# A change to a kernel

A Trainium2 kernel in Tile for eight cores. Each change is traced through the code before it is run; then its result is given, and at the end why.

## The inputs

From the reference program:

~~~python
kernel_name = 'mk_prb_d1_jaxref_r8_4b669b'
~~~

The reference program's inputs, by name, type and shape, before any split over the cores:

~~~text
L0_attn_x: bfloat16 [16, 512, 128]
L0_attn_W_qkv: bfloat16 [128, 3072]
L0_attn_b_qkv: bfloat16 [3072]
L0_attn_W_out: bfloat16 [1024, 128]
L0_attn_b_out: bfloat16 [128]
L0_ffn_wqkv: bfloat16 [2, 128, 1536]
L0_ffn_q_scale: bfloat16 [2, 64]
L0_ffn_k_scale: bfloat16 [2, 64]
L0_ffn_wo: bfloat16 [2, 512, 128]
L0_ffn_ln_g: bfloat16 [2, 128]
L0_ffn_ln_b: bfloat16 [2, 128]
L0_ffn_w1: bfloat16 [2, 128, 682]
L0_ffn_b1: bfloat16 [2, 682]
L0_ffn_w2: bfloat16 [2, 341, 128]
L0_ffn_b2: bfloat16 [2, 128]
~~~

## The kernel

This version passes the check below.

~~~python
import numpy as np
import ml_dtypes
import concourse.bass as bass
from concourse import mybir
BF = mybir.dt.bfloat16
F32 = mybir.dt.float32
ACT = mybir.ActivationFunctionType
ALU = mybir.AluOpType
def input_shard_spec():
    return {"L0_attn_x": (("core_a", "core_b", "hbm"), None, None)}
def _tables():
    D, n, win = 64, 512, 64
    half = np.arange(0, D, 2, dtype=np.float64)
    inv = 1.0 / 10000.0 ** (half / D)
    t = np.arange(n, dtype=np.float64)
    fr = t[:, None] * inv[None, :]
    fr = np.concatenate([fr, fr], -1)
    base = (half + 0.4 * D) / (1.4 * D)
    sc = base[None, :] ** ((t - n // 2) / float(win // 2))[:, None]
    sc = np.concatenate([sc, sc], -1)
    sign = np.where(np.arange(D) < D // 2, -1.0, 1.0)[None, :]
    cos, sin = np.cos(fr), np.sin(fr) * sign
    tabs = [cos * sc, sin * sc, cos / sc, sin / sc]
    out = np.stack([np.concatenate([a.T, a.T], 0) for a in tabs], 1)
    return np.ascontiguousarray(out.astype(np.float32)).astype(ml_dtypes.bfloat16)
def _consts():
    ident = np.eye(128)
    cent = np.eye(128) - 1.0 / 128
    mean = np.full((128, 128), 1.0 / 128)
    sel = np.zeros((128, 4, 128))
    for hp in range(4):
        sel[:64, hp, 2 * hp] = 1
        sel[64:, hp, 2 * hp + 1] = 1
    lm = np.zeros((128, 8, 64))
    p, q = np.arange(128)[:, None], np.arange(64)[None, :]
    bad = np.where(p < 64, q > p, q < p - 64)
    lm[:] = np.where(bad, -30000.0, 0.0)[:, None, :]
    lm[:64, 0, :] = -30000.0
    out = np.concatenate([ident, cent, mean, sel.reshape(128, 512), lm.reshape(128, 512)], 1)
    return np.ascontiguousarray(out.astype(np.float32)).astype(ml_dtypes.bfloat16)
def kernel(tc, ins, outs):
    nc = tc.nc
    V, A, G, P, S = nc.vector, nc.scalar, nc.gpsimd, nc.tensor, nc.sync
    x_d = ins["L0_attn_x"]
    out_d = outs[0]
    tab_d = nc.inline_tensor(_tables(), name="rot_tables")
    con_d = nc.inline_tensor(_consts(), name="consts")
    from contextlib import ExitStack
    with ExitStack() as es:
        es.enter_context(nc.allow_non_contiguous_dma("layouts"))
        es.enter_context(nc.allow_low_precision("bf16"))
        cp = es.enter_context(tc.tile_pool(name="const", bufs=1))
        wk = es.enter_context(tc.tile_pool(name="work", bufs=2))
        ps = es.enter_context(tc.tile_pool(name="psum", bufs=1, space=bass.MemoryType.PSUM))
        dp = es.enter_context(tc.tile_pool(name="dram", bufs=1, space=bass.MemoryType.DRAM))
        def ct(shape, name, dt=BF):
            return cp.tile(shape, dt, name=name)
        x_sb = ct([128, 8, 128], "x_sb")
        con = ct([128, 11 * 128], "con")
        ident, cent, meanm = con[:, 0:128], con[:, 128:256], con[:, 256:384]
        sel = con[:, 384:896].rearrange("p (h m) -> p h m", h=4)
        lmask = con[:, 896:1408]
        wf = [ct([128, 1536], f"wqkv{l}") for l in range(2)]
        wqkv = ct([128, 3072], "wqkv_m")
        scr = ct([4, 4, 32], "scr")
        tab = wk.tile([128, 4, 512], BF, name="tab", tag="oT", bufs=2)
        vrow = ct([15, 128], "vrow")
        qrow = ct([8, 128], "qrow")
        b1r = ct([2, 682], "b1r")
        wo = [ct([128, 4, 128], f"wo{l}") for l in range(2)]
        w1 = [ct([128, 682], f"w1_{l}") for l in range(2)]
        FB = [(0, 114), (114, 114), (228, 113)]
        w2 = [ct([114, 3, 128], f"w2_{l}") for l in range(2)]
        wout = ct([128, 8, 128], "wout")
        def load_x(b):
            S.dma_start(out=x_sb[:, 4 * b:4 * b + 4, :], in_=x_d[b, :, :].rearrange("(p k) c -> p k c", k=4))
        def load_ffn(l):
            S.dma_start(out=wo[l][:], in_=ins["L0_ffn_wo"][l, :, :].rearrange("(h p) c -> p h c", p=128))
            S.dma_start(out=w1[l][:], in_=ins["L0_ffn_w1"][l, :, :])
            S.dma_start(out=w2[l][:, 0:2, :], in_=ins["L0_ffn_w2"][l, 0:228, :].rearrange("(j p) c -> p j c", p=114))
            S.dma_start(out=w2[l][0:113, 2, :], in_=ins["L0_ffn_w2"][l, 228:341, :])
        G.dma_start(out=vrow[0:8, :], in_=ins["L0_attn_b_qkv"][2048:3072].rearrange("(h p) -> h p", p=128))
        G.dma_start(out=vrow[8:9, :], in_=ins["L0_attn_b_out"][:].rearrange("(o p) -> o p", o=1))
        G.dma_start(out=vrow[9:11, :], in_=ins["L0_ffn_ln_g"][:, :])
        G.dma_start(out=vrow[11:13, :], in_=ins["L0_ffn_ln_b"][:, :])
        G.dma_start(out=vrow[13:15, :], in_=ins["L0_ffn_b2"][:, :])
        load_x(0)
        S.dma_start(out=con[:, 0:128], in_=con_d[:, 0:128])
        load_x(1)
        S.dma_start(out=scr[0:2, 0:2, :], in_=ins["L0_ffn_q_scale"][:, :].rearrange("l (t d) -> l t d", t=2))
        S.dma_start(out=scr[2:4, 0:2, :], in_=ins["L0_ffn_k_scale"][:, :].rearrange("l (t d) -> l t d", t=2))
        S.dma_start(out=qrow[:], in_=ins["L0_attn_b_qkv"][0:1024].rearrange("(h p) -> h p", p=128))
        S.dma_start(out=wf[0][:], in_=ins["L0_ffn_wqkv"][0, :, :])
        S.dma_start(out=tab[:], in_=tab_d[:, :, :])
        S.dma_start(out=wqkv[:, 0:2048], in_=ins["L0_attn_W_qkv"][:, 0:2048])
        S.dma_start(out=wqkv[:, 2048:], in_=ins["L0_attn_W_qkv"][:, 2048:])
        S.dma_start(out=con[:, 128:], in_=con_d[:, 128:])
        load_ffn(0)
        S.dma_start(out=b1r[:], in_=ins["L0_ffn_b1"][:, :])
        S.dma_start(out=wf[1][:], in_=ins["L0_ffn_wqkv"][1, :, :])
        S.dma_start(out=wout[:], in_=ins["L0_attn_W_out"][:, :].rearrange("(h p) c -> p h c", p=128))
        load_ffn(1)
        eps = ct([128, 1], "eps", F32)
        V.memset(eps[:], 1e-5)
        def prep_scales():
            rep = ct([4, 2, 2, 2, 32], "screp")
            for hf in range(2):
                V.tensor_copy(out=rep[:, 0, hf, :, :], in_=scr[:, 0:2, :])
                V.tensor_copy(out=rep[:, 1, hf, 0, :], in_=scr[:, 1, :])
                V.tensor_copy(out=rep[:, 1, hf, 1, :], in_=scr[:, 0, :])
            sp_ = ps.tile([128, 2, 4], F32, name="scp", tag="m", bufs=4)
            for q in range(2):
                P.matmul(sp_[:, q, :], rep[:, q, :, :, :].rearrange("p h t d -> p (h t d)"), ident[0:4, 0:4],
                         start=True, stop=True)
            V.tensor_copy(out=scf[:], in_=sp_[:])
            prep_tab(0)
        scf = ct([128, 2, 4], "scf", F32)
        def prep_tab(l, eng=V):
            t = ct([128, 4, 512], f"ltab{l}")
            for i in range(4):
                col = 2 * (i // 2) + l
                eng.tensor_scalar(out=t[:, i, :], in0=tab[:, i, :], scalar1=scf[:, i % 2, col:col + 1], scalar2=None, op0=ALU.mult)
            ltab.append(t)
        ltab = []
        wrot = []
        def prep_wrot(l, eng):
            wr = ct([128, 1024], f"wrot{l}")
            sv = wf[l][:, 0:1024].rearrange("p (h t d) -> p h t d", t=2, d=32)
            dv = wr[:, :].rearrange("p (h t d) -> p h t d", t=2, d=32)
            eng.tensor_copy(out=dv[:, :, 0, :], in_=sv[:, :, 1, :])
            eng.tensor_copy(out=dv[:, :, 1, :], in_=sv[:, :, 0, :])
            wrot.append(wr)
        fvec = ct([128, 15], "fvec", F32)
        vecb = ct([128, 15], "vecb")
        qvec = ct([128, 8], "qvec", F32)
        obias = ct([128, 1], "obias", F32)
        b1f = [ct([114, 6], f"b1f{l}", F32) for l in range(2)]
        def prep_qvec():
            vp = ps.tile([128, 8], BF, name="vecq", tag="m", bufs=4)
            P.transpose(vp[:], qrow[:, :], ident[0:8, 0:8])
            V.tensor_copy(out=qvec[:], in_=vp[:])
        def prep_vecs():
            vp = ps.tile([128, 16], BF, name="vecp", tag="m", bufs=4)
            P.transpose(vp[:, 0:15], vrow[:, :], ident[0:15, 0:15])
            V.tensor_copy(out=fvec[:], in_=vp[:, 0:15])
            V.tensor_copy(out=vecb[:], in_=vp[:, 0:15])
        def prep_mlp(l):
            bp1 = ps.tile([114, 6, 2], F32, name="b1p", tag="m", bufs=4)
            for j, (o, n) in enumerate(FB):
                for g in range(2):
                    c = slice(g * 341 + o, g * 341 + o + n)
                    P.matmul(bp1[0:n, 2 * j + g, 0:1], w1[l][:, c], vecb[:, 11 + l:12 + l], start=True, stop=False)
                    P.matmul(bp1[0:n, 2 * j + g, 0:1], b1r[:, c], ident[0:2, l:l + 1], start=False, stop=True)
            V.tensor_copy(out=b1f[l][:, 0:4], in_=bp1[:, 0:4, 0])
            V.tensor_copy(out=b1f[l][0:113, 4:6], in_=bp1[0:113, 4:6, 0])
            G.tensor_scalar(out=w1[l][:], in0=w1[l][:], scalar1=fvec[:, 9 + l:10 + l], scalar2=None, op0=ALU.mult)
        def prep_out():
            bp = ps.tile([128, 1], F32, name="bp", tag="m", bufs=4)
            for hp in range(8):
                P.matmul(bp[:], wout[:, hp, :], vecb[:, hp:hp + 1], start=(hp == 0), stop=(hp == 7))
            V.tensor_scalar(out=obias[:], in0=bp[:], scalar1=fvec[:, 8:9], scalar2=fvec[:, 14:15], op0=ALU.add, op1=ALU.add)
        xnT = ct([128, 2, 512], "xnT")
        xT = [xnT, ct([128, 2, 512], "xT1", F32)]
        hT = ct([128, 2, 516], "hT")
        st = ct([128, 8, 6], "st", F32)
        mv = ct([128, 8, 2], "mv", F32)
        rs = ct([128, 8], "rs", F32)
        xn = wk.tile([128, 8, 128], BF, name="xn", tag="otm", bufs=2)
        A.preload_act_table_set("natural_log_exp_and_others")
        G.memset(hT[64:128, :, 0:1], 0.0)
        def layernorm(b):
            sl = slice(4 * b, 4 * b + 4)
            for k in range(4 * b, 4 * b + 4):
                V.bn_stats(out=st[:, k, :], in_=x_sb[:, k, :])
                V.bn_aggr(out=mv[:, k, :], in_=st[:, k, :])
            A.activation(out=rs[:, sl], in_=mv[:, sl, 1], func=ACT.Ln, bias=eps[:])
            A.activation(out=rs[:, sl], in_=rs[:, sl], func=ACT.Exp, scale=-0.5)
            tp = ps.tile([128, 512], BF, name="tp", tag="f", bufs=4)
            for k in range(4 * b, 4 * b + 4):
                V.tensor_scalar(out=xn[:, k, :], in0=x_sb[:, k, :], scalar1=mv[:, k, 0:1], scalar2=rs[:, k:k + 1],
                                op0=ALU.subtract, op1=ALU.mult)
                P.transpose(tp[:, (k % 4) * 128:(k % 4 + 1) * 128], xn[:, k, :], ident)
            tv = tp[:].rearrange("c (k p) -> c p k", k=4)
            V.tensor_copy(out=hT[0:64, b, 0:512].rearrange("c (p k) -> c p k", k=4), in_=tv[0:64])
            A.copy(out=hT[64:128, b, 1:513].rearrange("c (p k) -> c p k", k=4), in_=tv[64:128])
            A.copy(out=xnT[:, b, :].rearrange("c (p k) -> c p k", k=4), in_=tv)
        layernorm(0)
        prep_scales()
        prep_wrot(0, G)
        prep_qvec()
        va_l = [ct([128, 4, 8, 65], f"va_l{b}") for b in range(2)]
        va_m = [ct([128, 4, 8, 65], f"va_m{i}") for i in range(2)]
        for t in va_l + va_m:
            G.memset(t[:, :, :, 64:65], 1.0)
        va_s = [ct([128, 4, 520], f"va_s{b}") for b in range(2)]
        for t in va_s:
            G.memset(t[0:64, 0, :], 0.0)
        qk = [[ct([128, 576], f"qk{b}_{j}") for j in range(8)] for b in range(2)]
        for b in range(2):
            for j in range(4, 8):
                G.memset(qk[b][j][:, 0:64], 0.0)
        rdr = [[[dp.tile([8, 512], BF, name=f"rdr{l}{b}{g}") for g in range(2)] for b in range(2)] for l in range(2)]
        cnt = [0]
        cur = [0]
        def f_tile(shape, name, dt=F32):
            return ps.tile(shape, dt, name=name, tag="f", bufs=4)
        def m_tile(shape, name, dt=F32):
            return ps.tile(shape, dt, name=name, tag="m", bufs=4)
        def s_tile(name):
            return ps.tile([128, 512], F32, name=name, tag="m", bufs=4)
        nosync = mybir.DependencyInfo(mybir.DependencyClass.NoSync, mybir.DependencyReason.DATA)
        fence = {"since": [], "last": None}
        def actx(*a, **k):
            ins = A.activation(*a, **k).ins
            if fence["last"] is not None:
                tc.add_manual_dep(ins, fence["last"], nosync, reason="act table order")
            fence["since"].append(ins.name)
            return ins
        def gelu_begin():
            fence["block"] = []
        def gelu(**k):
            ins = A.activation(func=ACT.Gelu, **k).ins
            for nm in (fence["since"] if not fence["block"] else fence["block"][-1:]):
                tc.add_manual_dep(ins, nm, nosync, reason="act table order")
            fence["block"].append(ins.name)
        def gelu_end():
            pre = A.preload_act_table_set("natural_log_exp_and_others").ins
            tc.add_manual_dep(pre, fence["block"][-1], nosync, reason="act table order")
            fence["last"] = pre.name
            fence["since"] = []
        hT1 = ct([128, 2, 512], "hT1")
        G.memset(hT1[64:128, :, 0:1], 0.0)
        fin = []
        mine = [ct([128, 512], f"mine{b}") for b in range(2)]
        every = [dp.tile([128, 8, 512], BF, name="every0"), ct([128, 8, 512], "every1")]
        FBN = FB
        def ffn_attn(l, b, hin, xin):
            def rot_tile(j):
                pa = f_tile([128, 512], "pa")
                P.matmul(pa[:], wf[l][:, j * 128:(j + 1) * 128], hin[:, b, 0:512], start=True, stop=True)
                pb = f_tile([128, 512], "pb")
                P.matmul(pb[:], wrot[l][:, j * 128:(j + 1) * 128], hin[:, b, 0:512], start=True, stop=True)
                sq = wk.tile([128, 512], BF, name=f"sq{b}", bufs=5)
                actx(out=sq[:], in_=pa[:], func=ACT.Square)
                ti = 0 if j < 4 else 2
                t1 = wk.tile([128, 512], BF, name="t1", bufs=5)
                t2 = wk.tile([128, 512], BF, name="t2", bufs=5)
                V.tensor_tensor(out=t1[:], in0=pa[:], in1=ltab[l][:, ti, :], op=ALU.mult)
                V.tensor_tensor(out=t2[:], in0=pb[:], in1=ltab[l][:, ti + 1, :], op=ALU.mult)
                t3 = qk[b][j][:, 0:512] if j < 4 else qk[b][j][:, 64:576]
                G.tensor_tensor(out=t3, in0=t1[:], in1=t2[:], op=ALU.add)
                return sq, t3
            def norm_chain(g, sqs):
                ss = f_tile([128, 512], "ss")
                for i in range(4):
                    P.matmul(ss[:], sel[:, i, :], sqs[i][:], start=(i == 0), stop=(i == 3))
                ssc = wk.tile([8, 512], F32, name="ssc", bufs=1)
                V.tensor_scalar(out=ssc[:], in0=ss[0:8, :], scalar1=1e-24, scalar2=None, op0=ALU.max)
                actx(out=ssc[:], in_=ssc[:], func=ACT.Ln)
                rr = wk.tile([8, 512], BF, name="rr", bufs=2)
                actx(out=rr[:], in_=ssc[:], func=ACT.Exp, scale=-0.5)
                dr = rdr[l][b][g]
                S.dma_start(out=dr[:, :], in_=rr[:])
                rb = wk.tile([128, 4, 512], BF, name="rb", bufs=2)
                for hf in range(2):
                    src = dr[:, :].rearrange("(j t) n -> t j n", t=2)[hf:hf + 1, :, :]
                    S.dma_start(out=rb[hf * 64:(hf + 1) * 64, :, :], in_=src.to_broadcast([64, 4, 512]))
                return rb
            def apply_norm(rb, trs):
                for i in range(4):
                    (V if i < 2 else G).tensor_tensor(out=trs[i], in0=trs[i], in1=rb[:, i, :], op=ALU.mult)
            def scores(hp):
                pt = wk.tile([128, 2, 512], BF, name="ptl", tag=f"ptl{b}", bufs=2)
                sp = [f_tile([128, 512], f"sl{i}") for i in range(2)]
                for i in range(2):
                    P.matmul(sp[i][:], ident, lmask, start=True, stop=False)
                for w in range(8):
                    for i in range(2):
                        pr = slice(i * 64, (i + 1) * 64)
                        P.matmul(sp[i][:, w * 64:(w + 1) * 64], qk[b][4 + hp][pr, w * 64:w * 64 + 128],
                                 qk[b][hp][pr, w * 64:(w + 1) * 64], start=False, stop=(w == 7))
                for i in range(2):
                    actx(out=pt[:, i, :], in_=sp[i][:], func=ACT.Exp, scale=8.0)
                return pt[:].rearrange("p i (w q) -> p i w q", q=64)
            def values(hp, pv):
                for i in range(2):
                    h = 2 * hp + i
                    op = f_tile([128, 4, 65], "opl")
                    for m in range(4):
                        vv = va_s[b][:, m, h * 65:(h + 1) * 65]
                        P.matmul(op[0:64, m, :], pv[:, i, 2 * m, :], vv, start=True, stop=True)
                        P.matmul(op[64:128, m, :], pv[:, i, 2 * m + 1, :], va_l[b][:, m, h, :], start=True, stop=True)
                    rl = wk.tile([128, 4], F32, name="rl", bufs=4)
                    V.reciprocal(out=rl[:], in_=op[:, :, 64])
                    V.tensor_tensor(out=otok[:, :, h, :], in0=op[:, :, 0:64],
                                    in1=rl[:].unsqueeze(2).to_broadcast([128, 4, 64]), op=ALU.mult)
            if l == 0 and b == 1:
                layernorm(1)
            rbs, trs = [], []
            for g in range(2):
                sqs = []
                trs.append([])
                for j in (2 * g, 2 * g + 4, 2 * g + 1, 2 * g + 5):
                    sq, t3 = rot_tile(j)
                    sqs.append(sq)
                    trs[g].append(t3)
                    yield 1.3
                rbs.append(norm_chain(g, sqs))
                if g == 0:
                    for k in range(4):
                        vp = f_tile([128, 512], "vp")
                        P.matmul(vp[:], hin[:, b, k * 128:(k + 1) * 128], wf[l][:, 1024:1536], start=True, stop=True)
                        actx(out=va_l[b][:, k, :, 0:64], in_=vp[:].rearrange("p (h d) -> p h d", d=64), func=ACT.Copy)
                        if k % 2:
                            yield 0.8
                    vflat = va_l[b][:].rearrange("p k h d -> p k (h d)")
                    S.dma_start(out=va_s[b][0:64, 1:4, :], in_=vflat[64:128, 0:3, :])
                    S.dma_start(out=va_s[b][64:128, :, :], in_=vflat[0:64, :, :])
            apply_norm(rbs[0], trs[0])
            yield 1.0
            otok = wk.tile([128, 4, 8, 64], BF, name="otok", bufs=2)
            p0 = scores(0)
            yield 1.2
            p1 = scores(1)
            yield 1.2
            apply_norm(rbs[1], trs[1])
            values(0, p0)
            yield 1.2
            p2 = scores(2)
            yield 1.2
            values(1, p1)
            yield 1.0
            p3 = scores(3)
            yield 1.2
            values(2, p2)
            yield 1.0
            values(3, p3)
            yield 1.0
            oT = wk.tile([128, 4, 512], BF, name="oT", tag="oT", bufs=2)
            x1 = wk.tile([128, 512], F32, name="x1", bufs=2)
            h2 = wk.tile([128, 512], BF, name="h2", tag="h2", bufs=2)
            sq2 = wk.tile([128, 512], BF, name="sq2", bufs=2)
            lr = wk.tile([128, 512], F32, name="lr", bufs=1)
            hn = wk.tile([128, 512], BF, name="hn", bufs=2)
            G.memset(h2[64:128, 0:1], 0.0)
            for qb in range(0, 4, 2):
                tp = f_tile([128, 4, 2, 128], "tpl", BF)
                for q2 in range(2):
                    for hp in range(4):
                        P.transpose(tp[:, hp, q2, :], otok[:, qb + q2, 2 * hp:2 * hp + 2, :].rearrange("p h d -> p (h d)"), ident)
                V.tensor_copy(out=oT[:, :, qb * 128:(qb + 2) * 128], in_=tp[:].rearrange("p h q t -> p h (q t)"))
            yield 1.5
            np_ = 1
            w = 512 // np_
            for p in range(np_):
                if np_ == 2:
                    cur[0] = 1 - p
                c0, c1 = p * w, (p + 1) * w
                wp = f_tile([128, w], "wp")
                for hp in range(4):
                    P.matmul(wp[:], wo[l][:, hp, :], oT[:, hp, c0:c1], start=(hp == 0), stop=(hp == 3))
                V.tensor_tensor(out=x1[:, c0:c1], in0=wp[:], in1=xin[:, b, c0:c1], op=ALU.add)
                V.tensor_copy(out=h2[0:64, c0:c1], in_=x1[0:64, c0:c1])
                s0 = max(c0, 1)
                V.tensor_copy(out=h2[64:128, s0:c1], in_=x1[64:128, s0 - 1:c1 - 1])
                hc = f_tile([128, w], "hc")
                P.matmul(hc[:], cent, h2[:, c0:c1], start=True, stop=True)
                actx(out=sq2[:, c0:c1], in_=hc[:], func=ACT.Square)
                vr = f_tile([128, w], "vr")
                P.matmul(vr[:], meanm, sq2[:, c0:c1], start=True, stop=True)
                actx(out=lr[:, c0:c1], in_=vr[:], func=ACT.Ln, bias=eps[:])
                actx(out=lr[:, c0:c1], in_=lr[:, c0:c1], func=ACT.Exp, scale=-0.5)
                V.tensor_tensor(out=hn[:, c0:c1], in0=hc[:], in1=lr[:, c0:c1], op=ALU.mult)
            state[(l, b)] = (x1, hn)
            yield 4.0
        def pieces(l, b):
            return 2 if (l, b) == (1, 1) else 1
        state = {}
        def mlp_stage(l, b):
            g = mlp_steps(l, b)
            while True:
                try:
                    next(g)
                except StopIteration as e:
                    return e.value
        def mlp_steps(l, b):
            x1, hn = state[(l, b)]
            act = wk.tile([114, 3, 512], BF, name="act", bufs=2)
            np_ = pieces(l, b)
            w = 512 // np_
            for p in range(np_):
                cs = slice(p * w, (p + 1) * w)
                for j, (o, n) in enumerate(FB):
                    mk = f_tile
                    if np_ == 2:
                        cur[0] = 1 - j // 2
                        mk = m_tile if j == 1 else f_tile
                    gp = mk([128, w], "gp")
                    P.matmul(gp[0:n, :], w1[l][:, 341 + o:341 + o + n], hn[:, cs], start=True, stop=True)
                    ge = wk.tile([128, w], BF, name="ge", tag="ge", bufs=3)
                    gelu(out=ge[0:n, :], in_=gp[0:n, :], bias=b1f[l][0:n, 2 * j + 1:2 * j + 2])
                    ap_ = mk([128, w], "ap_")
                    P.matmul(ap_[0:n, :], w1[l][:, o:o + n], hn[:, cs], start=True, stop=True)
                    V.scalar_tensor_tensor(out=act[0:n, j, cs], in0=ap_[0:n, :], scalar=b1f[l][0:n, 2 * j:2 * j + 1],
                                           in1=ge[0:n, :], op0=ALU.add, op1=ALU.mult)
                    yield
            return act
        def mlp_out(l, b, act):
            x1, hn = state[(l, b)]
            if l == 0:
                yp = f_tile([128, 512], "yp")
                for j, (o, n) in enumerate(FB):
                    P.matmul(yp[:], w2[l][0:n, j, :], act[0:n, j, :], start=(j == 0), stop=(j == 2))
                V.scalar_tensor_tensor(out=xT[1][:, b, :], in0=yp[:], scalar=fvec[:, 13:14], in1=x1[:],
                                       op0=ALU.add, op1=ALU.add)
                V.tensor_copy(out=hT1[0:64, b, :], in_=xT[1][0:64, b, :])
                G.tensor_copy(out=hT1[64:128, b, 1:512], in_=xT[1][64:128, b, 0:511])
            else:
                xb = wk.tile([128, 512], BF, name="xb", tag="h2", bufs=2)
                V.tensor_scalar(out=xb[:], in0=x1[:], scalar1=obias[:], scalar2=None, op0=ALU.add)
                fin.append((b, xb, act))
        def finish(b, xb, act):
            np_ = pieces(1, b)
            m = 128 // np_
            mv_ = mine[b][:].rearrange("p (k c) -> p k c", k=4)
            for p in range(np_):
                cur[0] = 1 - p if np_ == 2 else b
                yp = f_tile([128, 4, 128], "yfin")
                pr = slice(p * m, (p + 1) * m)
                for k in range(4):
                    ck = slice(4 * m * p + k, 4 * m * (p + 1), 4)
                    P.matmul(yp[pr, k, :], xb[:, ck], ident, start=True, stop=False)
                    for j, (o, n) in enumerate(FB):
                        P.matmul(yp[pr, k, :], act[0:n, j, ck], w2[1][0:n, j, :], start=False, stop=(j == 2))
                V.tensor_tensor(out=mv_[pr], in0=yp[pr], in1=ypart[pr, 4 * b:4 * b + 4, :], op=ALU.add)
        def lockstep(gens, skew):
            gs = [[skew * b, g, b] for b, g in enumerate(gens)]
            t = 0.0
            while gs:
                e = min(gs, key=lambda e: e[0])
                cur[0] = e[2]
                try:
                    e[0] += next(e[1])
                except StopIteration:
                    gs.remove(e)
                    continue
                nt = min([e[0] for e in gs])
                if nt > t:
                    yield nt - t
                    t = nt
        def ffn_pair(skew0, skew1):
            yield from lockstep([ffn_attn(0, b, hT, xT[0]) for b in range(2)], skew0)
            yield 2.0
            gelu_begin()
            acts = []
            gs = [mlp_steps(0, b) for b in range(2)]
            while len(acts) < 2:
                for b in range(2):
                    cur[0] = b
                    try:
                        next(gs[b])
                    except StopIteration as e:
                        acts.append(e.value)
            gelu_end()
            for b in range(2):
                cur[0] = b
                mlp_out(0, b, acts[b])
            yield 2.0
            def last(b):
                yield from ffn_attn(1, b, hT1, xT[1])
                gelu_begin()
                act = mlp_stage(1, b)
                gelu_end()
                mlp_out(1, b, act)
                if b == 0 and done[0]:
                    finish(*fin.pop(0))
                yield 4.0
            yield from lockstep([last(b) for b in range(2)], skew1)
        ypart = ct([128, 8, 128], "ypart", F32)
        done = [False]
        SOFF = {0: 0, 1: 512, 3: 896, 2: 1024}
        def mha():
            otms = {}
            def vproj(u):
                b, hh = divmod(u, 2)
                for k in range(4):
                    vp = m_tile([128, 512], "vpm")
                    P.matmul(vp[:], xnT[:, b, k * 128:(k + 1) * 128], wqkv[:, 2048 + hh * 512:2048 + (hh + 1) * 512],
                             start=True, stop=True)
                    actx(out=va_m[u % 2][:, k, :, 0:64], in_=vp[:].rearrange("p (h d) -> p h d", d=64), func=ACT.Copy)
                    if k % 2:
                        yield 1.0
            def proj(n):
                b, hp = divmod(n, 8)
                qp = m_tile([128, 512], "qp")
                P.matmul(qp[:], wqkv[:, hp * 128:(hp + 1) * 128], xnT[:, b, :], start=True, stop=True)
                qs = wk.tile([128, 512], BF, name="qs", bufs=3)
                V.tensor_scalar(out=qs[:], in0=qp[:], scalar1=qvec[:, hp:hp + 1], scalar2=None, op0=ALU.add)
                kp = m_tile([128, 512], "kp")
                P.matmul(kp[:], wqkv[:, 1024 + hp * 128:1024 + (hp + 1) * 128], xnT[:, b, :], start=True, stop=True)
                ks = wk.tile([128, 512], BF, name="ks", bufs=3)
                actx(out=ks[:], in_=kp[:], func=ACT.Copy)
                return qs, ks
            def values(n, pt):
                u = n // 4
                if u not in otms:
                    otms[u] = wk.tile([128, 4, 8, 64], BF, name="otm", tag="otm", bufs=2)
                for i in range(2):
                    h = 2 * (n % 4) + i
                    op = m_tile([128, 4, 65], "opm")
                    for qb in range(4):
                        for kb in range(qb + 1):
                            o = SOFF[kb] + (qb - kb) * 128
                            P.matmul(op[:, qb, :], pt[:, i, o:o + 128], va_m[u % 2][:, kb, h, :], start=(kb == 0), stop=(kb == qb))
                    rl = wk.tile([128, 4], F32, name="rlm", bufs=4)
                    V.reciprocal(out=rl[:], in_=op[:, :, 64])
                    V.tensor_tensor(out=otms[u][:, :, h, :], in0=op[:, :, 0:64],
                                    in1=rl[:].unsqueeze(2).to_broadcast([128, 4, 64]), op=ALU.mult)
            def outproj(u):
                b, hh = divmod(u, 2)
                otm = otms[u]
                oT = wk.tile([128, 4, 512], BF, name="oTm", tag="oT", bufs=2)
                for qb in range(0, 4, 2):
                    tp = m_tile([128, 4, 2, 128], "tpm", BF)
                    for q2 in range(2):
                        for hp in range(4):
                            P.transpose(tp[:, hp, q2, :], otm[:, qb + q2, 2 * hp:2 * hp + 2, :].rearrange("p h d -> p (h d)"), ident)
                    V.tensor_copy(out=oT[:, :, qb * 128:(qb + 2) * 128], in_=tp[:].rearrange("p h q t -> p h (q t)"))
                    yield 0.9
                yp = m_tile([128, 4, 128], "ym")
                for k in range(4):
                    for hp in range(4):
                        P.matmul(yp[:, k, :], oT[:, hp, k::4], wout[:, 4 * hh + hp, :], start=(hp == 0), stop=(hp == 3))
                prev = x_sb[:, 4 * b:4 * b + 4, :] if hh == 0 else ypart[:, 4 * b:4 * b + 4, :]
                V.tensor_tensor(out=ypart[:, 4 * b:4 * b + 4, :], in0=yp[:], in1=prev, op=ALU.add)
                done[0] = done[0] or u == 1
                yield 0.5
            qk_next = proj(0)
            yield 0.8
            yield from vproj(0)
            pt_prev = None
            for n in range(16):
                qs, ks = qk_next
                pt = wk.tile([128, 2, 1280], BF, name="ptm", bufs=2)
                for u in range(3):
                    kbs = [(0, 0, 512)] if u == 0 else [(1, 0, 384), (3, 384, 128)] if u == 1 else [(2, 0, 256)]
                    w = 256 if u == 2 else 512
                    sp = [s_tile(f"sm{i}") for i in range(2)]
                    for kb, off, m in kbs:
                        for i in range(2):
                            pr = slice(i * 64, (i + 1) * 64)
                            P.matmul(sp[i][:, off:off + m], ks[pr, kb * 128:(kb + 1) * 128], qs[pr, kb * 128:512],
                                     start=True, stop=True)
                    for i in range(2):
                        actx(out=pt[:, i, u * 512:u * 512 + w], in_=sp[i][:, 0:w], func=ACT.Exp, scale=0.125)
                    for kb, off, m in kbs:
                        dv = pt[:, :, u * 512 + off:u * 512 + off + 128]
                        G.affine_select(out=dv, in_=dv, pattern=[[0, 2], [1, 128]], compare_op=ALU.is_ge,
                                        fill=0.0, base=0, channel_multiplier=-1)
                    if u == 0 and n < 15:
                        qk_next = proj(n + 1)
                    yield 1.1
                if pt_prev is not None:
                    values(n - 1, pt_prev)
                    yield 1.3
                pt_prev = pt
                if n == 0:
                    prep_tab(1, G)
                    prep_vecs()
                    prep_mlp(0)
                    prep_wrot(1, G)
                if n == 2:
                    prep_mlp(1)
                    prep_out()
                if n % 4 == 0 and n:
                    yield from outproj(n // 4 - 1)
                if n % 4 == 2 and n < 14:
                    yield from vproj(n // 4 + 1)
            values(15, pt_prev)
            yield 1.0
            yield from outproj(3)
        def weave(*gens):
            live = [[t0, g, sc, i] for i, (g, t0, sc) in enumerate(gens)]
            while live:
                e = min(live, key=lambda e: e[0])
                cur[0] = e[3]
                try:
                    e[0] += next(e[1]) * e[2]
                except StopIteration:
                    live.remove(e)
        weave((ffn_pair(4.0, 8.0), 0.0, 1.0), (mha(), 0.0, 0.76))
        for a in fin:
            finish(*a)
        with tc.collective(replica_groups=[list(range(8))], shared_outs=[e[:] for e in every], sems=2) as cc:
            for b in range(2):
                cc.remote_dma_broadcast_einops(every[b][:], mine[b][:], remote_sem=cc.sems[b], repeat="R p f -> S p R f")
            for b in range(2):
                cc.wait_inc(cc.sems[b], 16, acquire=[every[b][:]])
                for r4 in range(2):
                    S.dma_start(out=out_d[b + 8 * r4:b + 8 * r4 + 7:2, :, :].rearrange("r (p k) c -> p r (k c)", k=4),
                                in_=every[b][:, 4 * r4:4 * r4 + 4, :])
~~~

## The check

Each version is built for the chip and then run in the instruction-level simulator with its race detector on. The run must end, and the outputs must be finite and agree with the reference within bounds. A version can fail by a data race, a semaphore race, a deadlock, NaN or inf, wrong values, a read of memory that it has not written, or a refusal by the build. The simulator fills memory that was never written with NaN and refuses most reads of bytes that still belong to an earlier tile. Tile gives a tile its slot at its first write; tiles of one tag take their slots in the order in which the code first writes them, while other ready work may be reordered; a deadlock over slots is found when the kernel is built. The race detector takes semaphore waits and drains, with what follows from them, as order. Queue order serves between TensorE's matmuls and transposes, except in the row-tile case below; on another engine it does not order a compute instruction's write after an earlier compute instruction's read, whatever the distance. It also counts as data races, when nothing orders them, two engines on one PSUM bank and 32-partition quadrant, reads included; two matmuls from different row tiles of one tiling mode into one bank and quadrant; and two Pool instructions in which different Q7 cores both read or both write the same 16 partitions, the cores being counted from each operand's start partition. A wait on an engine's compute instruction covers its earlier compute instructions. Most reads of SBUF or PSUM bytes last written under another tensor's name are refused, padding included.

## Change 1, to the kernel above

~~~diff
--- before.py
+++ after.py
@@ -545,14 +545,21 @@
                 for u in range(3):
                     kbs = [(0, 0, 512)] if u == 0 else [(1, 0, 384), (3, 384, 128)] if u == 1 else [(2, 0, 256)]
                     w = 256 if u == 2 else 512
-                    sp = [s_tile(f"sm{i}") for i in range(2)]
+                    if u == 2:
+                        both = s_tile("sm")
+                        sp = [both[:, i * 256:(i + 1) * 256] for i in range(2)]
+                    else:
+                        sp = [s_tile(f"sm{i}") for i in range(2)]
                     for kb, off, m in kbs:
                         for i in range(2):
                             pr = slice(i * 64, (i + 1) * 64)
                             P.matmul(sp[i][:, off:off + m], ks[pr, kb * 128:(kb + 1) * 128], qs[pr, kb * 128:512],
                                      start=True, stop=True)
-                    for i in range(2):
-                        actx(out=pt[:, i, u * 512:u * 512 + w], in_=sp[i][:, 0:w], func=ACT.Exp, scale=0.125)
+                    if u == 2:
+                        actx(out=pt[:, :, 1024:1280], in_=both[:].rearrange("p (i m) -> p i m", i=2), func=ACT.Exp, scale=0.125)
+                    else:
+                        for i in range(2):
+                            actx(out=pt[:, i, u * 512:u * 512 + w], in_=sp[i][:, 0:w], func=ACT.Exp, scale=0.125)
                     for kb, off, m in kbs:
                         dv = pt[:, :, u * 512 + off:u * 512 + off + 128]
                         G.affine_select(out=dv, in_=dv, pattern=[[0, 2], [1, 128]], compare_op=ALU.is_ge,
~~~

### Trace

1. The diff in order.
   - Hunk part 1: for `u == 2` the two tiles `sm0`, `sm1` become one tile `both = s_tile("sm")`, [128, 512] F32, tag "m". `sp[0]` is its columns 0:256 and `sp[1]` its columns 256:512.
   - Hunk part 2: the matmul lines are unchanged, but at `u == 2` their outputs now fall in the one tile.
   - Hunk part 3: at `u == 2` one `actx` reads all 512 columns of `both` as [128, 2, 256] and writes `pt[:, :, 1024:1280]`. For `u` of 0 and 1 the two old activations stay.

2. Shapes of the score matmuls at `u == 2`. `kbs = [(2, 0, 256)]`, so `kb = 2`, `off = 0`, `m = 256`.
   - For `i = 0`, `pr` is 0:64. The stationary operand is `ks[0:64, 256:384]`, 64 rows by 128 columns, and the moving operand is `qs[0:64, 256:512]`, 64 by 256. The output is `both[:, 0:256]`, 128 partitions.
   - For `i = 1`, `pr` is 64:128. The operands are `ks[64:128, 256:384]` and `qs[64:128, 256:512]`, and the output is `both[:, 256:512]`.
   - Each output matches 128 by 256. `sp[i][:, off:off + m]` slices 0:256 of an access pattern 256 wide, so nothing runs out of bounds.

3. Bank count. `both` is 512 × 4 = 2048 bytes per partition, exactly one PSUM bank. Tags "f" and "m" hold four slots each, eight banks in all, as before. Columns 0:256 are bytes 0 to 1023 and columns 256:512 are bytes 1024 to 2047 of the same bank. Each matmul stays inside one bank.

4. Is the new activation legal and complete? The input is `both[:].rearrange("p (i m) -> p i m", i=2)`, [128, 2, 256] F32 read from PSUM by ScalarE. The output `pt[:, :, 1024:1280]` is [128, 2, 256] in SBUF with a row step of 1280 elements. Element (i, c) reads column 256·i + c, which matmul `i` wrote, and goes to `pt[:, i, 1024 + c]`. The old code wrote `pt[:, i, 1024:1024+256]`. The mapping is the same, and every byte read was written under the name of `both`.

5. Are values harmed by the flags? Both matmuls carry `start=True, stop=True`. The second start clears the written-bits of the whole bank on the quadrants it writes, the first one's columns included. The bits alone are cleared, not the data, and no later matmul adds to columns 0:256. So the flags leave the numbers right if the two writes land undisturbed.

6. Slots of tag "m". Per `u == 2` the code now takes one slot instead of two. First writes still come in code order: `both` is first written by the `i = 0` matmul and released after the one activation. Everything the activation waits for is two matmuls that read `ks` and `qs` alone, and both of those were made one trip earlier by `proj`. No cycle over slots can form out of needing fewer of them.

7. The order between the two matmuls into `both`. What places them in the array? The contraction is 64 rows, with operands starting at partition 0 and at partition 64. The Trainium skill's TensorE page says the row position follows from where the operands start in SBUF, so these are row tiles 0 and 64 of the same 64-row mode. The outputs start at PSUM partition 0 and span all four quadrants in both cases.

8. Does something order them? Between `P.matmul(sp[0]...)` and `P.matmul(sp[1]...)` the source has no other instruction; both read `ks` and `qs`, already waited for by the first. The first reader of the bank is the `actx`, after both. So no semaphore wait made by TensorE lies between them as a consequence of the first, and even if the scheduler moved other ready work in between, nothing makes it wait on the first matmul's completion. What remains is queue order. The PSUM page of the skill states that different row tiles cannot access one bank at the same time and that software must keep them apart; two such writes into one bank and quadrant raise a collision, or give silently wrong sums when small. Here each is 256 columns wide. The check's own terms exclude queue order across row tiles and count this pair as a race.

9. Could Tile add the wait itself? The overlap tracker serializes same-bank pairs of two different engines; a pair on TensorE gets queue order only, and the exception named there is exactly row tiles, which should have separate PSUM tiles.

10. Does other printed code share a bank between row tiles, which would make this suspicion suspect? For `u` of 0 and 1, `sp[0]` and `sp[1]` are separate tiles, hence separate banks; at `u == 1` the two `kb` blocks share a bank but with the same `i`, hence the same row tile. In `ffn_attn`'s `scores`, `sp[i]` is again one tile per `i`, and the `ident`/`lmask` matmul before them uses all 128 rows, another mode. `values` splits the output partitions with 128-row contractions, so those are column tiles. The one-tile-per-row-tile pattern holds everywhere until the edited branch.

11. How often is it met? The branch runs at `u == 2` for each of `n` = 0 to 15, so sixteen pairs, the first in trip `n = 0`. It depends on no schedule: the pair is adjacent, unordered and in one bank on all four quadrants.

12. The rest of the trip. `affine_select` at `u == 2` works on `pt[:, :, 1024:1152]` after the new activation, a dependency seen through `pt`. `fence["since"]` gets one name fewer, with no effect on the Gelu ordering beyond that.

13. Weighing. Shapes, operands, slots and values close without fault, and no build rule in the printed lines is broken. The one finding is the pair of row tiles 0 and 64 writing one PSUM bank with nothing but queue order, certain on every schedule. The forecast is a data race reported at the first `u == 2` score pair.

Verdict before the run: it fails with a data race (chance of passing: 4 in 100).

### Result

The version failed with a data race.

~~~text
concourse.bass_interp.WorkerRaceCondition: Worker process crashed during simulation: 1 (exit code 1), 2 (exit code 1), 3 (exit code 1), 4 (exit code 1), 5 (exit code 1), 6 (exit code 1), 7 (exit code 1), 8 (exit code 1)
Worker 1 raised bass_rust.PsumBankConflict: PSUM bank conflict (core 0): PE WRITE(sm_341) and the earlier PE WRITE(sm_341) both use PSUM bank 4, partitions 0-31, and nothing orders them: the earlier instruction is PE instruction #60 and engine PE is only synchronized with PE instructions through #48. PSUM collision: two Tensor Engine matmuls from different row tiles (stationary operands at SBUF partitions 0 and 64, tiling mode 64x128) write the same PSUM bank quadrant (partitions 0-127 and 0-127) without ordering. The PE array runs different row tiles of one tiling mode concurrently; on trn2 t [cut]
Prior Instruction I-342 :  PE Matmult wait:S[Activation_88]>=16 out=[dt.float32@sm_341_set:[[512, 128], [1, 256]]] in=[dt.bfloat16@qs_275_set+256:[[512, 64], [1, 256]], dt.bfloat16@ks_279_set+256:[[512, 64], [1, 128]]] start_tensor_calc=True stop_tensor_calc=True tile_size=(64, 128) tile_position=(0, 0) ldweights=False  layer=timed_kernel
Current Instruction I-343 :  PE Matmult out=[dt.float32@sm_341_set+256:[[512, 128], [1, 256]]] in=[dt.bfloat16@qs_275_set+33024:[[512, 64], [1, 256]], dt.bfloat16@ks_279_set+33024:[[512, 64], [1, 128]]] start_tensor_calc=True stop_tensor_calc=True tile_size=(64, 128) tile_position=(64, 0) ldweights=False  update:S[PE_88]+=2 layer=timed_kernel
Prior Instruction Traceback:
File "kernel.py", line 598, in kernel
weave((ffn_pair(4.0, 8.0), 0.0, 1.0), (mha(), 0.0, 0.76))
File "kernel.py", line 595, in weave
e[0] += next(e[1]) * e[2]
File "kernel.py", line 556, in mha
P.matmul(sp[i][:, off:off + m], ks[pr, kb * 128:(kb + 1) * 128], qs[
~~~

## Trying a fix

Steps 7 to 9 found this fault: I-342 (tile_position (0, 0)) and I-343 (tile_position (64, 0)) are the `i = 0` and `i = 1` matmuls into `sm_341`. PE is synchronized only through #48, short of #60. A repair keeping one bank and one activation must make the second matmul wait for the first.

~~~diff
--- before.py
+++ after.py
@@ -556,4 +556,6 @@
                             P.matmul(sp[i][:, off:off + m], ks[pr, kb * 128:(kb + 1) * 128], qs[pr, kb * 128:512],
                                      start=True, stop=True)
+                            if u == 2 and i == 0:
+                                V.tensor_copy(out=both[:, 256:257], in_=both[:, 0:1])
                     if u == 2:
                         actx(out=pt[:, :, 1024:1280], in_=both[:].rearrange("p (i m) -> p i m", i=2), func=ACT.Exp, scale=0.125)
~~~

The copy reads column 0 of the first matmul and writes column 256, which the second overwrites with `start=True`. Both are true data dependencies across engines, so TensorE waits for VectorE, which waited for the first matmul, on all 128 partitions. No slot or byte is added and no value changes. The remaining risk is a fault that the first stop hid, or an altered instruction order; slot use still falls by one per trip, so that risk weighs little. Chance of passing: 90 in 100.

The patched version passed the check.

The pass confirms that the copy orders the two matmuls and that slots and values hold; the patched version was not run on a chip. It cures the race and keeps one tile and one activation, but gives up the overlap of the two row tiles at `u == 2` and adds sixteen VectorE copies. "must make the second matmul wait for the first" is too strong: one 128-row matmul on zero-padded `qs` would need no such wait.

## Why change 1 failed

The deciding rule stands in the message, in the check and in the Trainium skill's PSUM page: queue order does not separate TensorE writes from different row tiles of one tiling mode in one bank and quadrant. Before the change, one `s_tile` per `i` kept the two writes in separate banks.

A chip would be harmed: the same page reports error 1004 for such writes at four or more fp32 columns, and each here has 256 (this kernel on a chip: not run).

The trace in hindsight. Step 8 decided it, with steps 7 and 9; all three hold. The recounts hold too: 2048 bytes fill one bank, 1024 fall to each half, and sixteen pairs arise.

Step 6 is false in "both of those were made one trip earlier by `proj`" for the first trip: at `n = 0` they come from `qk_next = proj(0)` before the loop. Its "Everything the activation waits for is two matmuls" also leaves out the edge that `actx` adds to `fence["last"]` once a `gelu_end` has been traced; the activations before the change had that edge as well. The slot finding stands.

The failing run settles the question of step 9: the printed I-343 has no wait. It stopped before the values were compared. The patched version keeps the shared bank and both `start=True` flags and passed, which bears out steps 4 and 5 once the two writes are ordered.

To carry over. When a change packs two TensorE outputs into one PSUM tile, compare the SBUF start partitions of their operands: outputs of different row tiles of one tiling mode that share a 32-partition quadrant need separate banks, or a wait or an explicit drain that covers the first write's completion, even when their columns are disjoint.
